# A change to a kernel

A Trainium2 kernel in Tile for eight cores. Each change is traced through the code before it is run; then its result is given, and at the end why.

## The inputs

From the reference program:

~~~python
kernel_name = 'mk_xattn_ffn_d1_seqx_r4_061976'
~~~

The reference program's inputs, by name, type and shape, before any split over the cores:

~~~text
x: bfloat16 [8, 256, 512]
ctx_2048: bfloat16 [8, 256, 512]
L0_xattn_Wq: bfloat16 [512, 512]
L0_xattn_Wk: bfloat16 [128, 512]
L0_xattn_Wv: bfloat16 [128, 512]
L0_xattn_Wfc: bfloat16 [512, 512]
L0_xattn_bfc: bfloat16 [512]
L0_ffn_gate_weight: bfloat16 [8, 512]
L0_ffn_gate_w: bfloat16 [8, 352, 512]
L0_ffn_up_w: bfloat16 [8, 352, 512]
L0_ffn_down_w: bfloat16 [8, 512, 352]
L0_ffn_sh_gate_w: bfloat16 [704, 512]
L0_ffn_sh_up_w: bfloat16 [704, 512]
L0_ffn_sh_down_w: bfloat16 [512, 704]
~~~

## The kernel

This version passes the check below. Parts that the changes do not touch are left out, as marked.

~~~python
from contextlib import ExitStack
import concourse.bass as bass
import concourse.tile as tile
from concourse import mybir
from concourse.libnrt import PhysicalAddress, get_dma_mask_from_physical, logical_to_physical_core_id
from concourse.masks import make_identity
from concourse.kernels.custom_comms.operand import DstId, remote_transfer
BF = mybir.dt.bfloat16
F32 = mybir.dt.float32
ALU = mybir.AluOpType
ACT = mybir.ActivationFunctionType
AX = mybir.AxisListType
ENG = mybir.EngineType
GROUPS = [list(range(8))]
ALL = ("core_a", "core_b", "hbm")
P = 128
FC = [(0, 128), (128, 128), (256, 96)]
OVER = 1e34
VMAX = 1e3
SHIFT = 180.0
NK = 32
LIMIT = 64
PIECES = [(0, 1, 4, 0, 2), (1, 4, 8, 0, 1), (2, 4, 8, 1, 2)]
def input_shard_spec():
    return {
        "x": (ALL, None, None),
        "ctx_2048": (ALL, None, None),
        "L0_ffn_gate_w": (ALL, None, None),
        "L0_ffn_up_w": (ALL, None, None),
        "L0_ffn_down_w": (ALL, None, None),
        "L0_ffn_sh_gate_w": ("hbm", ("core_a", "core_b")),
        "L0_ffn_sh_up_w": ("hbm", ("core_a", "core_b")),
        "L0_ffn_sh_down_w": (("core_a", "core_b"), "hbm"),
    }
def _mask(arm, r):
    first = arm.logical - arm.logical % 8
    src, dst = (logical_to_physical_core_id(first + i, arm.node_id_4, trn_type="TRN2") for i in (r, 0))
    return src, dst, get_dma_mask_from_physical(src, dst)
def kernel(tc: tile.TileContext, ins: dict, outs: list) -> None:
# ... lines 40 to 42 left out
    V, S, G, T = nc.vector, nc.scalar, nc.gpsimd, nc.tensor
    ORDERED = {ENG.PE, ENG.DVE, ENG.Activation}
    with ExitStack() as es:
# ... lines 46 to 51 left out
        xs = big.tile([P, 2, 512], BF, name="xs")
        cs = st0.tile([P, 2, 512], BF, name="cs")
        wk = st0.tile([P, 512], BF, name="wk")
        wq = st0.tile([P, 4, 512], BF, name="wq")
        rx = big.tile([P, 8192], BF, name="rx")
# ... lines 57 to 61 left out
        sgu = stage.tile([P, 2, 3, 128], BF, name="sgu")
# ... lines 63 to 65 left out
        bfc = stage.tile([1, 512], BF, name="bfc")
        rw = stage.tile([8, 512], BF, name="rw")
# ... lines 68 to 73 left out
        nc.sync.dma_start(out=wv, in_=ins["L0_xattn_Wv"][:, :])
        for w, nm in enumerate(("L0_ffn_sh_gate_w", "L0_ffn_sh_up_w")):
            nc.sync.dma_start(out=sgu[:, w, 0:2, :], in_=ins[nm][0:256, :].rearrange("(a p) d -> p a d", p=P))
            nc.sync.dma_start(out=sgu[:96, w, 2, :], in_=ins[nm][256:352, :])
# ... lines 78 to 87 left out
        dummy = st0.tile([P, 512], BF, name="dummy")
        identt = big.tile([P, P], BF, name="ident")
        ident = identt[:]
        Kp = big.tile([P, 8, 256], BF, name="Kp")
        KB = big.tile([P, 8, 4, NK], BF, name="KB")
        Qaug = big.tile([P, 2, 32, 32], BF, name="Qaug")
        selK = st0.tile([P, 8, 4, 32], BF, name="selK")
        shA = stage.tile([P, 1088], BF, name="shA")
        exA = [stage.tile([P, 8 * fn + 512], BF, name=f"exA{j}") for j, (f0, fn) in enumerate(FC)]
        V1 = big.tile([P, 2, 8, 17], BF, name="V1")
        nhalf = big.tile([P, 1], F32, name="nhalf")
        biasK = big.tile([P, 1], F32, name="biasK")
        V.memset(dummy[:], 0.0)
        G.memset(shA[:, 960:1088].bitcast(F32), 0.0)
        make_identity(nc, ident)
        G.memset(nhalf[:], -0.5)
        G.memset(selK[:].rearrange("p a b c -> p (a b c)").bitcast(F32), 0.0)
        G.memset(Qaug[:].rearrange("p a b c -> p (a b c)").bitcast(F32), 0.0)
        G.memset(Qaug[:, :, :, 17], SHIFT)
        G.memset(V1[:], 1.0)
        G.memset(exA[2][:, 768:1280].bitcast(F32), 0.0)
        ln, stats_done = {}, [False, False]
        def ln_stats(src, t, name):
            st = work.tile([P, 6], F32, name=name + "st")
            mv = work.tile([P, 2], F32, name=name + "mv")
            ve = work.tile([P, 1], F32, name=name + "ve")
            rs = work.tile([P, 1], F32, name=name + "rs")
            ln[name, t] = (mv, rs)
            V.bn_stats(out=st[:], in_=src)
            yield
            V.bn_aggr(out=mv[:], in_=st[:])
            yield
            V.tensor_scalar_add(ve[:], mv[:, 1:2], 1e-5)
            G.tensor_tensor(out=rs[:], in0=ve[:], in1=nhalf[:], op=ALU.pow)
        def evac(o, i, eng, scale=None):
            if eng == "v":
                if scale is None:
                    V.tensor_copy(o, i)
                else:
                    V.tensor_scalar_mul(o, i, scale)
            elif eng == "g":
                G.tensor_copy(o, i)
            elif scale is None:
                S.copy(o, i)
            else:
                S.mul(o, i, scale)
        xn = st0.tile([P, 2, 512], BF, name="xn")
        xnT = st0.tile([P, 4, 256], BF, name="xnT")
        cT = stage.tile([P, 4, 256], BF, name="cT")
        wkT = st0.tile([P, 4, P], BF, name="wkT")
        wvT = stage.tile([P, 4, P], BF, name="wvT")
        wqT = st0.tile([P, 4, 512], BF, name="wqT")
        kT = st0.tile([P, 256], BF, name="kT")
        wfcT = big.tile([P, 4, 512], BF, name="wfcT")
        rwT = big.tile([P, 4, 8], BF, name="rwT")
        a_sh = big.tile([P, 8, 1088], BF, name="a_sh")
        a_ex = [big.tile([P, 8, 8 * fn + 512], BF, name=f"a_ex{j}") for j, (f0, fn) in enumerate(FC)]
        QM0 = big.tile([P, 2, 8, 128], BF, name="QM0")
        cc_cm = tc.collective(replica_groups=GROUPS, sems=4,
                              shared_outs=[a_sh[:], a_ex[0][:], a_ex[1][:], a_ex[2][:]])
        cc = cc_cm.__enter__()
        sems = cc.sems
        arrivals = []
        def arrive():
            sem, inc, dst = arrivals.pop(0)
            cc.wait_inc(sem, inc, acquire=[dst])
        def bcast(i, dst, src):
            inc = cc.remote_dma_broadcast_einops(dst, src, remote_sem=sems[i], repeat="R p f -> S p R f")
            arrivals.append((sems[i], inc, dst))
        def tr4(pool, src, dst, n_in=P, n_out=P, eng="v", scale=None, name="pf"):
            pt = pool.tile([P, 4, 128], BF, name=name)
            for k in range(4):
                T.transpose(pt[:n_out, k, 0:n_in], src(k), identt[:n_in, 0:n_in])
            yield
            evac(dst, pt[:n_out, :, 0:n_in], eng, scale)
        def run(g):
            for _ in g:
                pass
        def rows(w, *idx):
            return lambda k: w[idx + (slice(k * 128, (k + 1) * 128),)]
        def qtr(pool, t, c0, n, dst, name="pf", eng="v"):
            pt = pool.tile([P, 4, 128], BF, name=name)
            for c in range(n):
                T.transpose(pt[:, c, :], Qaug[:, t, 4 * (c0 + c):4 * (c0 + c) + 4, :].rearrange("p h s -> p (h s)"), ident)
            yield
            evac(dst, pt[:, 0:n, :], eng)
        SC = {"v": "v", "a": "a", "g": "v"}
        def f_sgu(pool, g):
            pt = pool.tile([P, 2, 352], BF, name="pf")
            for w in range(2):
                for j, (f0, fn) in enumerate(FC):
                    T.transpose(pt[:, w, f0:f0 + fn], sgu[:fn, w, j, :], identt[:fn, 0:fn])
            yield
            evac(shA[:, 0:704].rearrange("p (w f) -> p w f", w=2), pt[:], g)
        def f_sd(pool, g):
            pt = pool.tile([P, 3, 128], BF, name="pf")
            for j, (f0, fn) in enumerate(FC):
                T.transpose(pt[:fn, j, :], sd[:, f0:f0 + fn], ident)
            yield
            evac(shA[:, 704:960].rearrange("p (a d) -> p a d", a=2), pt[:, 0:2, :], "a", 0.5)
            evac(shA[:96, 960:1088], pt[:96, 2, :], "a", 0.5)
            bcast(0, a_sh[:], shA[:])
# ... lines 190 to 194 left out
        def pj(shape):
            npj[0] += 1
            return psT.tile(shape, F32, name=f"st{npj[0] % 4}")
        def kproj(i, eng):
            kp2 = pj([P, 2, 256])
            for j in range(2):
                T.matmul(kp2[:, j, :], selK[:, 2 * i + j, :, :].rearrange("p r s -> p (r s)"), kT[:], start=True, stop=True)
            yield
            if eng == "v":
                V.tensor_scalar_add(Kp[:, 2 * i:2 * i + 2, :], kp2[:], biasK[:])
            else:
                S.activation(Kp[:, 2 * i:2 * i + 2, :], kp2[:], ACT.Identity, bias=biasK[:])
        def kdiag(c):
            for r in range(4):
                sl = slice(32 * r, 32 * r + 17)
                V.tensor_copy(KB[sl, c:c + 4, r, :], Kp[sl, c:c + 4, 0:NK])
        def qproj(t, eng, tile_):
            for k in range(4):
                T.matmul(tile_[:], xnT[:, k, t * 128:(t + 1) * 128], wqT[:, k, :], start=(k == 0), stop=(k == 3))
            yield
            evac(Qaug[:, t, :, 0:16], tile_[:].rearrange("p (h d) -> p h d", d=16), eng)
        def f_xnT(pool, t, g):
            return tr4(pool, rows(xn, slice(None), t), xnT[:, :, t * 128:(t + 1) * 128], eng=g, name="pf")
        def f_norm(t):
            V.tensor_scalar(xn[:, t, :], xs[:, t, :], ln["ln1", t][0][:, 0:1], ln["ln1", t][1][:], ALU.subtract, ALU.mult)
        def f_v(pool, t):
            vps = pool.tile([P, 512], F32, name="pf")
            for k in range(4):
                T.matmul(vps[:, 0:128], cT[:, k, t * 128:(t + 1) * 128], wvT[:, k, :], start=(k == 0), stop=(k == 3))
            yield
            evac(V1[:, t, :, 0:16], vps[:, 0:128].rearrange("p (g d) -> p g d", g=8), "v")
        fills = [lambda p, g: tr4(p, rows(wv, slice(None)), wvT[:], eng=g, name="pf"),
                 lambda p, g: f_v(p, 0), lambda p, g: f_v(p, 1),
                 ]
        def f_gate(pool, j, fn, w, off, g):
            v = exA[j][:, 0:8 * fn].rearrange("p (k w f) -> p k w f", k=4, w=2)
            return tr4(pool, lambda k: w[:fn, j, k * 128:(k + 1) * 128], v[:, :, off, :], n_in=fn, eng=g, name="pf")
        def f_down(pool, j, f0, fn, g):
            yield from tr4(pool, lambda k: dw[:, k, f0:f0 + fn],
                           exA[j][:fn, 8 * fn:8 * fn + 512].rearrange("p (k f) -> p k f", k=4), n_out=fn, eng=SC[g], scale=0.5, name="pf")
            bcast(1 + j, a_ex[j][:], exA[j][:])
        for j, (f0, fn) in enumerate(FC):
            fills += [lambda p, g, j=j, fn=fn: f_gate(p, j, fn, gw, 0, g), lambda p, g, j=j, fn=fn: f_gate(p, j, fn, uw, 1, g),
                      lambda p, g, j=j, f0=f0, fn=fn: f_down(p, j, f0, fn, g)]
        def f_bfcT(pool, g):
            pt = pool.tile([P, 512], F32, name="pf")
            for k in range(4):
                T.matmul(pt[:, k:k + 1], bfc[0:1, k * 128:(k + 1) * 128], onesm[0:1, 0:1], start=True, stop=True)
            yield
            evac(bfcT[:], pt[:, 0:4], "v")
        def f_wg(pool, g):
            pt = pool.tile([P, 512], F32, name="pf")
            ptv = pt[:, 0:32].rearrange("p (i e) -> p i e", i=4)
            for i in range(4):
                for a in range(4):
                    T.matmul(ptv[:, i, :], wfc[:, a, i * 128:(i + 1) * 128], rwT[:, a, :], start=(a == 0), stop=(a == 3))
            yield
            V.tensor_copy(wg32[:], ptv)
            V.tensor_copy(wg[:, 0], wg32[:])
            V.tensor_tensor(out=wg[:, 1], in0=wg32[:], in1=wg[:, 0], op=ALU.subtract)
        def f_L0(pool, g):
            pt = pool.tile([P, 512], F32, name="pf")
            for k in range(4):
                T.matmul(pt[:, 16:24], onesm[:], rwT[:, k, :], start=(k == 0), stop=(k == 3))
            for t in range(2):
                for k in range(4):
                    T.matmul(pt[:, 8 * t:8 * t + 8], xsT[:, k, t * 128:(t + 1) * 128], rwT[:, k, :], start=(k == 0), stop=False)
                for k in range(4):
                    T.matmul(pt[:, 8 * t:8 * t + 8], bfcT[:, k:k + 1].to_broadcast([P, P]), rwT[:, k, :], start=False, stop=(k == 3))
            yield
            V.tensor_copy(L0[:], pt[:, 0:16].rearrange("p (t e) -> p t e", t=2))
            V.tensor_scalar_mul(nsg[:], pt[:, 16:24], -1.0)
        fills += [lambda p, g, a=a: tr4(p, rows(wfc, slice(None), a), wfcT[:, :, a * 128:(a + 1) * 128], eng=g, name="pf") for a in range(4)]
        fills += [lambda p, g: tr4(p, rows(rw, slice(None)), rwT[:], n_in=8, eng=g, name="pf"), f_bfcT,
                  lambda p, g: tr4(p, rows(xs, slice(None), 0), xsT[:, :, 0:128], eng=g, name="pf"),
                  lambda p, g: tr4(p, rows(xs, slice(None), 1), xsT[:, :, 128:256], eng=g, name="pf"), f_wg, f_L0]
        def chain_a(t, pool, name, eng):
            ta = tr4(pool, rows(att, slice(None), t), attT[:, :, t * 128:(t + 1) * 128], eng=eng, name=name)
            next(ta)
            yield "x"
            run(ta)
            yield "x"
            pp = pool.tile([P, 512], F32, name=name)
            for k in range(4):
                T.matmul(pp[:], attT[:, k, t * 128:(t + 1) * 128], wfcT[:, k, :], start=(k == 0), stop=(k == 3))
            lg = pool.tile([P, 512], F32, name=name)
            for k in range(4):
                for p in range(2):
                    T.matmul(lg[:, 0:8], attT[:, k, t * 128:(t + 1) * 128], wg[:, p, k, :],
                             start=(k == 0 and p == 0), stop=(k == 3 and p == 1))
            yield "x"
            V.tensor_tensor(out=x1[:, t, :], in0=pp[:], in1=xb[:, t, :], op=ALU.add)
            z1 = work.tile([P, 8], F32, name="z1")
            V.tensor_tensor(out=z1[:], in0=lg[:, 0:8], in1=L0[:, t, :], op=ALU.add)
            yield
            yield from ln_stats(x1[:, t, :], t, "ln2")
            stats_done[t] = True
            mv, rs = ln["ln2", t]
            z = work.tile([P, 8], F32, name="z")
            ln["z", t] = z
            V.scalar_tensor_tensor(out=z[:], in0=nsg[:], scalar=mv[:, 0:1], in1=z1[:], op0=ALU.mult, op1=ALU.add)
        def chain_pre(t, pool, name, e0, e1):
            yield from chain_a(t, pool, name, e0)
            yield "x"
            yield "x"
            make_h(t, V)
            cb = chain_b(t)
            next(cb)
            yield "x"
            yield "x"
            th = tr4(pool, rows(h, slice(None), t), hT[:, :, t * 128:(t + 1) * 128], eng=e1, name=name)
            next(th)
            yield "x"
            run(th)
            overflow(t)
            yield from cb
        def chain_post(t, pool, name, e1):
            r = rank(t, pool, name)
            next(r)
            yield "x"
            onehot(t, next(r))
            yield "x"
            for k in range(4):
                g = gather(t, k, pool, name, e1[k])
                next(g)
                yield "x"
                run(g)
            yield "x"
            ts = slotsT(t, pool, name, "v")
            next(ts)
            yield "x"
            run(ts)
        def make_h(t, eng):
            mv, rs = ln["ln2", t]
            eng.tensor_scalar(h[:, t, :], x1[:, t, :], mv[:, 0:1], rs[:], ALU.subtract, ALU.mult)
        def chain_b(t):
            mv, rs = ln["ln2", t]
            z = ln["z", t]
            V.tensor_reduce(out=gsb[:, t, 0:4], in_=z[:].rearrange("p (g e) -> p g e", e=2), op=ALU.max, axis=AX.X)
            yield
            g8 = work.tile([P, 8], F32, name="g8")
            V.max(out=g8[:], in_=gsb[:, t, :])
            yield
            pen = work.tile([P, 4], F32, name="pen")
            V.tensor_scalar(pen[:], gsb[:, t, 0:4], g8[:, 1:2], -1e30, ALU.is_lt, ALU.mult)
            le = work.tile([P, 8], F32, name="le")
            V.tensor_scalar(le[:], z[:], g8[:, 0:1], rs[:], ALU.subtract, ALU.mult)
            ex = work.tile([P, 8], F32, name="ex")
            sm = work.tile([P, 1], F32, name="sm")
            S.activation(ex[:], le[:], ACT.Exp, accum_out=sm[:])
            yield
            me = work.tile([P, 8], F32, name="me")
            V.tensor_tensor(out=me[:].rearrange("p (g e) -> p g e", e=2), in0=z[:].rearrange("p (g e) -> p g e", e=2),
                            in1=pen[:].unsqueeze(2).to_broadcast([P, 4, 2]), op=ALU.add)
            yield
            M = work.tile([P, 8], F32, name="Ma")
            for i in range(2):
                m8 = work.tile([P, 8], F32, name=f"m8{i}")
                V.max(out=m8[:], in_=me[:])
                yield
                ix = work.tile([P, 8], mybir.dt.uint32, name=f"ix{i}")
                V.max_index(out=ix[:], in_max=m8[:], in_values=me[:])
                yield
                ixf = work.tile([P, 1], F32, name=f"ixf{i}")
                V.tensor_copy(ixf[:], ix[:, 0:1])
                yield
                if i == 0:
                    V.tensor_scalar(M[:], iota8[:], ixf[:], None, ALU.is_equal)
                    rsm = work.tile([P, 1], F32, name="rsm")
                    V.reciprocal(rsm[:], sm[:])
                    yield
                    me2 = work.tile([P, 8], F32, name="me2")
                    V.scalar_tensor_tensor(out=me2[:], in0=M[:], scalar=-2e30, in1=me[:], op0=ALU.mult, op1=ALU.add)
                    me = me2
                    yield
                else:
                    V.scalar_tensor_tensor(out=Mb[:, t, :], in0=iota8[:], scalar=ixf[:], in1=M[:], op0=ALU.is_equal, op1=ALU.add)
                    yield
            V.scalar_tensor_tensor(out=wt[:, t, :], in0=ex[:], scalar=rsm[:], in1=Mb[:, t, :], op0=ALU.mult, op1=ALU.mult)
        def rank(t, pool, name):
            rk = pool.tile([P, 512], F32, name=name)
            T.matmul(rk[:, 0:8], ltri[:], Mb[:, t, :], start=True, stop=True)
            T.matmul(rk[:, 8:16], onesm[:], Mb[:, t, :], start=True, stop=True)
            T.matmul(rk[:, 16:19], onesm[:], over[:, t, :], start=True, stop=True)
            yield
            rp = work.tile([P, 8], BF, name="rp")
            V.scalar_tensor_tensor(out=rp[:], in0=rk[:, 0:8], scalar=1.0, in1=Mb[:, t, :], op0=ALU.add, op1=ALU.mult)
            V.tensor_scalar(cnt[:, t, 0:8], rk[:, 8:16], 1.0, 64.0, ALU.max, ALU.min)
            V.tensor_reduce(out=cnt[:, t, 8:9], in_=rk[:, 8:19], op=ALU.max, axis=AX.X)
            yield rp
        def overflow(t):
            V.tensor_copy(smx[:, t, 2:3], vmx[:])
            V.tensor_scalar(over[:, t, :], smx[:, t, :], OVER, 256.0, ALU.is_gt, ALU.mult)
        def onehot(t, rp):
            V.tensor_tensor(out=oh[:, t], in0=iota1[:, 0:64].unsqueeze(1).to_broadcast([P, 8, 64]),
                            in1=rp[:].unsqueeze(2).to_broadcast([P, 8, 64]), op=ALU.is_equal)
            G.tensor_tensor(out=ohw[:, t], in0=oh[:, t], in1=wt[:, t, :].unsqueeze(2).to_broadcast([P, 8, 64]), op=ALU.mult)
        def gather(t, k, pool, name, eng):
            pg = pool.tile([P, 512], F32, name=name)
            T.matmul(pg[:], h[:, t, k * 128:(k + 1) * 128], oh[:, t].rearrange("p e s -> p (e s)"), start=True, stop=True)
            yield
            evac(hs[t][:, k, :], pg[:], eng)
        def slotsT(t, pool, name, eng):
            ohf = ohw[:, t].rearrange("p e s -> p (e s)")
            return tr4(pool, lambda k: ohf[:, k * 128:(k + 1) * 128], ohT[:, t], eng=eng, name=name)
        Es, ovs, QM1 = {}, {}, {}
        def stA(i):
            t, c = divmod(2 * i, 8)
            sp = psF.tile([P, 2, 4, NK], F32, name="pf")
            for j in range(2):
                T.matmul(sp[:, j], QM0[:, t, c + j, :], KB[:, c + j], start=True, stop=True)
            V.reduce_max(out=Qaug[:, t, 4 * c:4 * c + 8, 16], in_=sp[:].rearrange("p j r k -> p (j r) k"), axis=AX.X)
        def stB(i):
            t, c = divmod(2 * i, 8)
            QM1[i] = work.tile([P, 2, 128], BF, name="QM1", bufs=3)
            return qtr(psF, t, c, 2, QM1[i][:])
        def stC(i):
            t, c = divmod(2 * i, 8)
            sts = [psT.tile([P, 2, 2, 128], F32, name=f"st{r}") for r in range(4)]
            for j in range(2):
                for kt in range(2):
                    for r in range(4):
                        sl = slice(32 * r, 32 * r + 32)
                        T.matmul(sts[r][:, j, kt, :], Kp[sl, c + j, kt * 128:(kt + 1) * 128], QM1[i][sl, j, :],
                                 start=True, stop=True)
            for r in range(4):
                E = sEp.tile([P, 2, 2, 128], BF, name="E")
                S.activation(E[:], sts[r][:], ACT.Exp, scale=0.25)
                Es[i, r] = E
        def stD(i):
            t, c = divmod(2 * i, 8)
            if c % 4 == 0:
                ovs[i // 2] = psO.tile([P, 16, 17], F32, name="ov")
            ov = ovs[i // 2]
            for r in range(4):
                E = Es.pop((i, r))
# ... lines 431 to 434 left out
            if c % 4 == 2:
                rc = work.tile([P, 16], F32, name="rc")
                V.reciprocal(rc[:], ov[:, :, 16])
                V.tensor_reduce(out=smx[:, t, c // 4:c // 4 + 1], in_=ov[:, :, 16], op=ALU.max, axis=AX.X)
                V.tensor_tensor(out=att[:, t, (c // 4) * 256:(c // 4) * 256 + 256].rearrange("p (h d) -> p h d", d=16),
                                in0=ov[:, :, 0:16], in1=rc[:].unsqueeze(2).to_broadcast([P, 16, 16]), op=ALU.mult)
        def f_vmx(pool, g):
            V.tensor_reduce(out=vmx[:], in_=V1[:].rearrange("p a b c -> p (a b c)"), op=ALU.max, axis=AX.X, apply_absolute_value=True)
            V.tensor_scalar_mul(vmx[:], vmx[:], OVER / VMAX)
            yield
        c0 = chain_pre(0, psF, "pf", "v", "a")
        wvT_, v0_, v1_, *ex, w0, w1, w2, w3, rw_, bf_, xs0, xs1, wg_, l0_ = fills
        q1_ = lambda p, g: qproj(1, g, p.tile([P, 512], F32, name="pf"))
        qm_ = [lambda p, g, i=i: qtr(p, 1, 4 * i, 4, QM0[:, 1, 4 * i:4 * i + 4, :], eng=g) for i in range(2)]
        fills = [wvT_, v0_, v1_, lambda p, g: f_xnT(p, 1, g),
                 q1_, ex[0], ex[1], qm_[0],
# ... lines 451 to 454 left out
        def fill(engs):
            for g in engs:
                if fills:
                    run(fills.pop(0)(psF, g))
        def adv(nd=3):
            for _ in range(nd):
                if next(c0, "x") == "x":
                    return
        FILL = ["vvvv", "vvvv", "vvvv", "vvvvv", "vvvvv", "vvv", "vv", "", ""]
        def step(i):
            def more():
                if i >= LATE:
                    adv()
# ... lines 468 to 485 left out
        LATE = 5
        with tc.manual_schedule(engines=ORDERED):
            pd = psO.tile([P, 512], F32, name="ov")
# ... lines 489 to 553 left out
            stA(1)
        with tc.manual_schedule(engines={ENG.PE, ENG.Pool}):
            step(0)
            step(1)
        st0_cm.__exit__(None, None, None)
        mid = es.enter_context(tc.sbuf_pool(name="mid", bufs=1))
        sA = es.enter_context(tc.sbuf_pool(name="sA", bufs=2))
        onesm = mid.tile([P, P], BF, name="onesm")
        ltri = mid.tile([P, P], BF, name="ltri")
        iotai = mid.tile([P, P], mybir.dt.int32, name="iotai")
        iota1 = mid.tile([P, P], BF, name="iota1")
        iota8 = mid.tile([P, 8], F32, name="iota8")
        gsb = mid.tile([P, 2, 8], F32, name="gsb")
        att = mid.tile([P, 2, 512], BF, name="att")
        attT = mid.tile([P, 4, 256], BF, name="attT")
        xsT = mid.tile([P, 4, 256], BF, name="xsT")
        xb = mid.tile([P, 2, 512], F32, name="xb")
        x1 = mid.tile([P, 2, 512], F32, name="x1")
        h = mid.tile([P, 2, 512], BF, name="h")
        hT = mid.tile([P, 4, 256], BF, name="hT")
        oh = mid.tile([P, 2, 8, 64], BF, name="oh")
        ohw = mid.tile([P, 2, 8, 64], BF, name="ohw")
        ohT = mid.tile([P, 2, 4, P], BF, name="ohT")
        hs = [mid.tile([P, 4, 512], BF, name=f"hs{t}") for t in range(2)]
        wg = mid.tile([P, 2, 4, 8], BF, name="wg")
        wg32 = mid.tile([P, 4, 8], F32, name="wg32")
        bfcT = mid.tile([P, 4], BF, name="bfcT")
        L0 = mid.tile([P, 2, 8], F32, name="L0")
        nsg = mid.tile([P, 8], F32, name="nsg")
        wt = mid.tile([P, 2, 8], BF, name="wt")
        Mb = mid.tile([P, 2, 8], BF, name="Mb")
        cnt = mid.tile([P, 2, 9], mybir.dt.int32, name="cnt")
        vmx = mid.tile([P, 1], F32, name="vmx")
        over = mid.tile([P, 2, 3], BF, name="over")
        cnt8 = mid.tile([P, 1], mybir.dt.int32, name="cnt8")
        smx = mid.tile([P, 2, 3], F32, name="smx")
        fin = mid.tile([P, 2, 512], BF, name="fin")
        def tables():
# ... lines 592 to 598 left out
            for t in range(2):
                G.tensor_tensor(out=xb[:, t, :], in0=xs[:, t, :], in1=bfcB, op=ALU.add)
            G.memset(rx[:, 7904:8192].bitcast(F32), 0.0)
            for c0 in (3072, 4608):
                G.memset(rx[96:128, c0:c0 + 512].bitcast(F32), 0.0)
        with tc.manual_schedule(engines={ENG.PE, ENG.Pool}):
            step(2)
            tables()
            for i in range(3, 9):
                step(i)
        assert not fills
        run(c0)
        ps_cm.close()
        def silu_mul(b):
            gv, uv = (x_[:, 0:384] for x_ in b)
            th = sA.tile([P, 384], F32, name="th")
            S.activation(th[:], gv, ACT.Tanh, scale=0.5)
            yield
            sl = sA.tile([P, 384], F32, name="sl")
            V.scalar_tensor_tensor(out=sl[:], in0=th[:], scalar=1.0, in1=gv, op0=ALU.add, op1=ALU.mult)
            a = sA.tile([P, 384], BF, name="a", bufs=3)
            V.tensor_tensor(out=a[:], in0=uv, in1=sl[:], op=ALU.mult)
            yield a
        def shared_gu(t, hb, b):
            for j in range(3):
                for w in range(2):
                    c0 = w * 352 + j * 128
                    for k in range(4):
                        T.matmul(b[w][:, j * 128:(j + 1) * 128], a_sh[:, 2 * k + hb, c0:c0 + 128], hT[:, k, t * 128:(t + 1) * 128],
                                 start=(k == 0), stop=(k == 3))
        def shared_down(hb, a, acc_, first):
            for j, (f0, fn) in enumerate(FC):
                T.matmul(acc_[:], a[:fn, j * 128:(j + 1) * 128], a_sh[:fn, hb::2, 704 + j * 128:832 + j * 128],
                         start=(first and j == 0), stop=False)
        def pair_gu(t, q, b, sr=None):
            for ei in range(2):
                e = 2 * q + ei
                for j, (f0, fn) in enumerate(FC):
                    for w in range(2):
                        for k in range(4):
                            c0 = k * 2 * fn + w * fn
                            o = b[w][:, (2 * j + ei) * 64:(2 * j + ei) * 64 + 64]
                            i_ = hs[t][:, k, e * 64:(e + 1) * 64]
                            if sr is not None:
                                o, i_ = o.shape_from_register(sr[e]), i_.shape_from_register(sr[e])
                            T.matmul(o, a_ex[j][:, e, c0:c0 + P], i_, start=(k == 0), stop=(k == 3))
        def pair_down(q, a, y):
            for j, (f0, fn) in enumerate(FC):
                for ei in range(2):
                    T.matmul(y[64 * ei:64 * ei + 64, :], a[:fn, (2 * j + ei) * 64:(2 * j + ei) * 64 + 64],
                             a_ex[j][:fn, 2 * q + ei, 8 * fn:8 * fn + 512], start=(j == 0), stop=(j == 2))
        def pair_scatter(t, q, y, acc_, eng, last):
            ys = sA.tile([P, 512], BF, name="ys")
            evac(ys[:], y[:], eng)
            yield
            T.matmul(acc_[:], ohT[:, t, q, :], ys[:], start=False, stop=last)
        with tc.psum_pool(name="psA", bufs=1) as psA, tc.psum_pool(name="psY", bufs=3) as psY, \
                tc.psum_pool(name="psG", bufs=1) as psG, tc.manual_schedule(engines={ENG.Pool}):
            acc = [psA.tile([P, 512], F32, name="acc")]
            gu = [[psG.tile([P, 512], F32, name=f"gu{b}{w}") for w in range(2)] for b in range(2)]
            for b in gu:
                for w in range(2):
                    T.matmul(b[w][:], Kp[:, 0, 0:128], Qaug[:, 0, 0:16, :].rearrange("p h s -> p (h s)"), start=True, stop=True)
            sr = [T.shape_register(e) for e in range(8)]
            def counts(t):
                _, regs = nc.values_load_multi_w_load_instructions(cnt[0:1, t, 0:8], engines=[ENG.PE], min_val=1, max_val=64,
                                                                   skip_runtime_bounds_check_because="clamped to 1..64 when written")
                for i in range(2):
                    T.move_shape(sr[4 * i:4 * i + 4], [[(1, v)] for v in regs[4 * i:4 * i + 4]])
            def chain1():
                yield from chain_pre(1, psY, "py", "v", "a")
                yield "x"
                yield from chain_post(1, psY, "py", "vava")
            c0, c1 = chain_post(0, psY, "py", "vava"), chain1()
            def adv(nd=3):
                for c in (c0, c1):
                    for _ in range(nd):
                        if next(c, "x") == "x":
                            break
            units = [(t, kind, q) for t in range(2) for kind, n in (("s", 2), ("p", 4)) for q in range(n)]
            N = len(units)
            flag = None
            gs, sc = {}, {}
            for n in range(N + 2):
                if n == 0:
                    arrive()
                if n == 2:
                    run(c0)
                    while not stats_done[1] and next(c1, "end") != "end":
                        pass
                    while arrivals:
                        arrive()
                    cc_cm.__exit__(None, None, None)
                    cc = es.enter_context(tc.collective(replica_groups=GROUPS, sems=3, shared_outs=[every]))
                if n < N:
                    t, kind, q = units[n]
                    if (kind, q) == ("p", 0):
                        run((c0, c1)[t])
                        if t == 1:
                            V.tensor_reduce(out=cnt8[:], in_=cnt[:, :, 8], op=ALU.max, axis=AX.X)
                            flag = nc.values_load(cnt8[0:1, :], min_val=0, max_val=1 << 20,
                                                  skip_runtime_bounds_check_because="a sum of counts")
                        counts(t)
                    b = gu[n % 2]
                    if kind == "s":
                        shared_gu(t, q, b)
                    else:
                        pair_gu(t, q, b, sr)
                    gs[n] = silu_mul(b)
                    next(gs[n])
                if 0 <= n - 1 < N:
                    a = next(gs[n - 1])
                adv()
                if n - 2 in sc:
                    for _ in sc.pop(n - 2):
                        pass
                    t2, kind2, q2 = units[n - 2]
                    if q2 == 3:
                        V.tensor_tensor(out=fin[:, t2, :], in0=acc[t2][:], in1=x1[:, t2, :], op=ALU.add)
                        acc.append(psA.tile([P, 512], F32, name="acc") if t2 == 0 else None)
                adv()
                if 0 <= n - 1 < N:
                    t1, kind1, q1 = units[n - 1]
                    if kind1 == "s":
                        shared_down(q1, a, acc[t1], q1 == 0)
                    else:
                        y = psY.tile([P, 512], F32, name="py")
                        pair_down(q1, a, y)
                        sc[n - 1] = pair_scatter(t1, q1, y, acc[t1], "a", q1 == 3)
                        next(sc[n - 1])
                adv()
        def general():
            with tc.psum_pool(name="gS", bufs=1) as gS, tc.psum_pool(name="gT", bufs=2) as gT,                     tc.psum_pool(name="gO", bufs=1) as gO, tc.psum_pool(name="gF", bufs=1) as gF:
                for i in range(16):
                    t, c = divmod(i, 8)
                    for r in range(4):
                        sl = slice(32 * r, 32 * r + 32)
                        sp = gS.tile([P, 512], F32, name=f"gs{r}")
                        T.matmul(sp[:, 0:256], QM0[sl, t, c, :], Kp[sl, c, :], start=True, stop=True)
                        V.reduce_max(out=Qaug[:, t, 4 * c + r:4 * c + r + 1, 16], in_=sp[:, 0:256], axis=AX.X)
                    qm = work.tile([P, 2, 128], BF, name="QM1", bufs=3)
                    run(qtr(gF, t, c, 1, qm[:, 0:1, :]))
                    if c % 4 == 0:
                        ov = gO.tile([P, 16, 17], F32, name="gov")
                    for r in range(4):
                        sl = slice(32 * r, 32 * r + 32)
                        st = gT.tile([P, 2, 128], F32, name="gst")
                        for kt in range(2):
                            T.matmul(st[:, kt, :], Kp[sl, c, kt * 128:(kt + 1) * 128], qm[sl, 0, :], start=True, stop=True)
                        E = sEp.tile([P, 2, 2, 128], BF, name="E")
                        S.activation(E[:, 0], st[:], ACT.Exp, scale=0.25)
                        for kt in range(2):
                            T.matmul(ov[:, 4 * (c % 4) + r, :], E[:, 0, kt, :], V1[:, kt, c, :], start=(kt == 0), stop=(kt == 1))
                    if c % 4 == 3:
                        rc = work.tile([P, 16], F32, name="rc")
                        V.reciprocal(rc[:], ov[:, :, 16])
                        V.tensor_tensor(out=att[:, t, (c // 4) * 256:(c // 4) * 256 + 256].rearrange("p (h d) -> p h d", d=16),
                                        in0=ov[:, :, 0:16], in1=rc[:].unsqueeze(2).to_broadcast([P, 16, 16]), op=ALU.mult)
            with tc.psum_pool(name="gA", bufs=1) as gA, tc.psum_pool(name="gY", bufs=3) as gY:
                acc = gA.tile([P, 512], F32, name="gacc")
                b = [gA.tile([P, 512], F32, name=f"ggu{w}") for w in range(2)]
                for t in range(2):
                    run(chain_a(t, gY, "gy", "v"))
                    make_h(t, V)
                    run(chain_b(t))
                    r = rank(t, gY, "gy")
                    next(r)
                    rpk = mid.tile([P, 8], BF, name=f"rpk{t}")
                    V.tensor_copy(rpk[:], next(r)[:])
                    run(tr4(gY, rows(h, slice(None), t), hT[:, :, t * 128:(t + 1) * 128], name="gy"))
                    for hb in range(2):
                        shared_gu(t, hb, b)
                        *_, a = silu_mul(b)
                        shared_down(hb, a, acc, hb == 0)
                    for lo in range(2):
                        if lo:
                            V.tensor_scalar_add(rpk[:], rpk[:], -64.0)
                        onehot(t, rpk)
                        for k in range(4):
                            run(gather(t, k, gY, "gy", "v"))
                        run(slotsT(t, gY, "gy", "v"))
                        for q in range(4):
                            pair_gu(t, q, b)
                            *_, a = silu_mul(b)
                            y = gY.tile([P, 512], F32, name="gy")
                            pair_down(q, a, y)
                            run(pair_scatter(t, q, y, acc, "v", lo == 1 and q == 3))
                    V.tensor_tensor(out=fin[:, t, :], in0=acc[:], in1=x1[:, t, :], op=ALU.add)
        with tc.If(flag > LIMIT):
            general()
        for arm in tc.SwitchCoreId([ENG.Pool]):
            rank = arm.logical % 8
            if rank:
                src_core, dst_core, mask = _mask(arm, rank)
                pa = PhysicalAddress.from_phys(dst_core)
                for i, r0, r1, t0, t1 in PIECES:
                    if r0 <= rank < r1:
                        cc.remote_dma_fused([remote_transfer(
                            dst_ids=[DstId(rid=pa.rid, pnc=pa.pnc)], dma_engine_mask=mask, remote_sem=cc.sems[i].sem,
                            src=fin[:, t0:t1, :], dst=every[:, rank, t0:t1, :])])
            else:
                cc.wait_entry_barrier(synchronizes=[every])
                for i, r0, r1, t0, t1 in PIECES:
                    n_inc = sum(bin(_mask(arm, r)[2]).count("1") for r in range(r0, r1))
                    cc.wait_inc(cc.sems[i], n_inc, acquire=[every[:, r0:r1, t0:t1, :]])
        nc.sync.dma_start(out=out[0].rearrange("(t p) d -> p t d", p=P), in_=fin[:])
        q = 0
        for i, r0, r1, t0, t1 in PIECES:
            for r in range(r0, r1):
                (nc.scalar, nc.sync)[q % 2].dma_start(out=out[r].rearrange("(t p) d -> p t d", p=P)[:, t0:t1], in_=every[:, r, t0:t1, :])
                q += 1
~~~

## The check

Each version is built for the chip and then run in the instruction-level simulator with its race detector on. The run must end, and the outputs must be finite and agree with the reference within bounds. A version can fail by a data race, a semaphore race, a deadlock, NaN or inf, wrong values, a read of memory that it has not written, or a refusal by the build. The simulator fills memory that was never written with NaN and refuses most reads of bytes that still belong to an earlier tile. Tile gives a tile its slot at its first write; tiles of one tag take their slots in the order in which the code first writes them, while other ready work may be reordered; a deadlock over slots is found when the kernel is built. The race detector takes semaphore waits and drains, with what follows from them, as order. Queue order serves between TensorE's matmuls and transposes, except in the row-tile case below; on another engine it does not order a compute instruction's write after an earlier compute instruction's read, whatever the distance. It also counts as data races, when nothing orders them, two engines on one PSUM bank and 32-partition quadrant, reads included; two matmuls from different row tiles of one tiling mode into one bank and quadrant; and two Pool instructions in which different Q7 cores both read or both write the same 16 partitions, the cores being counted from each operand's start partition. A wait on an engine's compute instruction covers its earlier compute instructions. Most reads of SBUF or PSUM bytes last written under another tensor's name are refused, padding included.

## Change 1, to the kernel above

~~~diff
--- before.py
+++ after.py
@@ -379,8 +379,7 @@
             yield
             rp = work.tile([P, 8], BF, name="rp")
             V.scalar_tensor_tensor(out=rp[:], in0=rk[:, 0:8], scalar=1.0, in1=Mb[:, t, :], op0=ALU.add, op1=ALU.mult)
-            V.tensor_scalar(cnt[:, t, 0:8], rk[:, 8:16], 1.0, 64.0, ALU.max, ALU.min)
-            V.tensor_reduce(out=cnt[:, t, 8:9], in_=rk[:, 8:19], op=ALU.max, axis=AX.X)
+            V.tensor_reduce(out=cnt[:, t:t + 1], in_=rk[:, 8:19], op=ALU.max, axis=AX.X)
             yield rp
         def overflow(t):
             V.tensor_copy(smx[:, t, 2:3], vmx[:])
@@ -393,10 +392,17 @@
             pg = pool.tile([P, 512], F32, name=name)
             T.matmul(pg[:], h[:, t, k * 128:(k + 1) * 128], oh[:, t].rearrange("p e s -> p (e s)"), start=True, stop=True)
             yield
-            evac(hs[t][:, k, :], pg[:], eng)
+            evac(hs[:, k, :, t, :], pg[:].rearrange("p (e s) -> p e s", e=8), eng)
         def slotsT(t, pool, name, eng):
+            rs = slice(64 * t, 64 * t + 64)
+            pt = pool.tile([P, 8, 128], BF, name=name)
+            for e in range(8):
+                T.transpose(pt[rs, e, :], ohw[:, t, e, :], ident)
+            yield
+            evac(ohT[rs], pt[rs], eng)
+        def slotsP(t, pool, name, eng):
             ohf = ohw[:, t].rearrange("p e s -> p (e s)")
-            return tr4(pool, lambda k: ohf[:, k * 128:(k + 1) * 128], ohT[:, t], eng=eng, name=name)
+            return tr4(pool, lambda k: ohf[:, k * 128:(k + 1) * 128], ohP[:], eng=eng, name=name)
         Es, ovs, QM1 = {}, {}, {}
         def stA(i):
             t, c = divmod(2 * i, 8)
@@ -573,8 +579,9 @@
         hT = mid.tile([P, 4, 256], BF, name="hT")
         oh = mid.tile([P, 2, 8, 64], BF, name="oh")
         ohw = mid.tile([P, 2, 8, 64], BF, name="ohw")
-        ohT = mid.tile([P, 2, 4, P], BF, name="ohT")
-        hs = [mid.tile([P, 4, 512], BF, name=f"hs{t}") for t in range(2)]
+        ohT = mid.tile([P, 8, P], BF, name="ohT")
+        ohP = mid.tile([P, 4, P], BF, name="ohP")
+        hs = mid.tile([P, 4, 8, 2, 64], BF, name="hs")
         wg = mid.tile([P, 2, 4, 8], BF, name="wg")
         wg32 = mid.tile([P, 4, 8], F32, name="wg32")
         bfcT = mid.tile([P, 4], BF, name="bfcT")
@@ -582,7 +589,7 @@
         nsg = mid.tile([P, 8], F32, name="nsg")
         wt = mid.tile([P, 2, 8], BF, name="wt")
         Mb = mid.tile([P, 2, 8], BF, name="Mb")
-        cnt = mid.tile([P, 2, 9], mybir.dt.int32, name="cnt")
+        cnt = mid.tile([P, 2], mybir.dt.int32, name="cnt")
         vmx = mid.tile([P, 1], F32, name="vmx")
         over = mid.tile([P, 2, 3], BF, name="over")
         cnt8 = mid.tile([P, 1], mybir.dt.int32, name="cnt8")
@@ -630,41 +637,27 @@
             for j, (f0, fn) in enumerate(FC):
                 T.matmul(acc_[:], a[:fn, j * 128:(j + 1) * 128], a_sh[:fn, hb::2, 704 + j * 128:832 + j * 128],
                          start=(first and j == 0), stop=False)
-        def pair_gu(t, q, b, sr=None):
-            for ei in range(2):
-                e = 2 * q + ei
-                for j, (f0, fn) in enumerate(FC):
-                    for w in range(2):
-                        for k in range(4):
-                            c0 = k * 2 * fn + w * fn
-                            o = b[w][:, (2 * j + ei) * 64:(2 * j + ei) * 64 + 64]
-                            i_ = hs[t][:, k, e * 64:(e + 1) * 64]
-                            if sr is not None:
-                                o, i_ = o.shape_from_register(sr[e]), i_.shape_from_register(sr[e])
-                            T.matmul(o, a_ex[j][:, e, c0:c0 + P], i_, start=(k == 0), stop=(k == 3))
-        def pair_down(q, a, y):
+        def expert_gu(e, b):
             for j, (f0, fn) in enumerate(FC):
-                for ei in range(2):
-                    T.matmul(y[64 * ei:64 * ei + 64, :], a[:fn, (2 * j + ei) * 64:(2 * j + ei) * 64 + 64],
-                             a_ex[j][:fn, 2 * q + ei, 8 * fn:8 * fn + 512], start=(j == 0), stop=(j == 2))
-        def pair_scatter(t, q, y, acc_, eng, last):
+                for w in range(2):
+                    for k in range(4):
+                        c0 = k * 2 * fn + w * fn
+                        T.matmul(b[w][:, j * 128:(j + 1) * 128], a_ex[j][:, e, c0:c0 + P], hs[:, k, e].rearrange("p t s -> p (t s)"),
+                                 start=(k == 0), stop=(k == 3))
+        def expert_down(e, a, y):
+            for j, (f0, fn) in enumerate(FC):
+                T.matmul(y[:], a[:fn, j * 128:(j + 1) * 128], a_ex[j][:fn, e, 8 * fn:8 * fn + 512], start=(j == 0), stop=(j == 2))
+        def expert_scatter(e, y, acc_):
             ys = sA.tile([P, 512], BF, name="ys")
-            evac(ys[:], y[:], eng)
-            yield
-            T.matmul(acc_[:], ohT[:, t, q, :], ys[:], start=False, stop=last)
-        with tc.psum_pool(name="psA", bufs=1) as psA, tc.psum_pool(name="psY", bufs=3) as psY, \
+            evac(ys[:], y[:], "a")
+            yield
+            for t in range(2):
+                rs = slice(64 * t, 64 * t + 64)
+                T.matmul(acc_[t][:], ohT[rs, e, :], ys[rs, :], start=False, stop=(e == 7))
+        with tc.psum_pool(name="psA", bufs=1) as psA, tc.psum_pool(name="psY", bufs=2) as psY, \
                 tc.psum_pool(name="psG", bufs=1) as psG, tc.manual_schedule(engines={ENG.Pool}):
-            acc = [psA.tile([P, 512], F32, name="acc")]
+            acc = [psA.tile([P, 512], F32, name=f"acc{t}") for t in range(2)]
             gu = [[psG.tile([P, 512], F32, name=f"gu{b}{w}") for w in range(2)] for b in range(2)]
-            for b in gu:
-                for w in range(2):
-                    T.matmul(b[w][:], Kp[:, 0, 0:128], Qaug[:, 0, 0:16, :].rearrange("p h s -> p (h s)"), start=True, stop=True)
-            sr = [T.shape_register(e) for e in range(8)]
-            def counts(t):
-                _, regs = nc.values_load_multi_w_load_instructions(cnt[0:1, t, 0:8], engines=[ENG.PE], min_val=1, max_val=64,
-                                                                   skip_runtime_bounds_check_because="clamped to 1..64 when written")
-                for i in range(2):
-                    T.move_shape(sr[4 * i:4 * i + 4], [[(1, v)] for v in regs[4 * i:4 * i + 4]])
             def chain1():
                 yield from chain_pre(1, psY, "py", "v", "a")
                 yield "x"
@@ -675,9 +668,8 @@
                     for _ in range(nd):
                         if next(c, "x") == "x":
                             break
-            units = [(t, kind, q) for t in range(2) for kind, n in (("s", 2), ("p", 4)) for q in range(n)]
+            units = [("s", t, hb) for t in range(2) for hb in range(2)] + [("e", e, 0) for e in range(8)]
             N = len(units)
-            flag = None
             gs, sc = {}, {}
             for n in range(N + 2):
                 if n == 0:
@@ -691,42 +683,54 @@
                     cc_cm.__exit__(None, None, None)
                     cc = es.enter_context(tc.collective(replica_groups=GROUPS, sems=3, shared_outs=[every]))
                 if n < N:
-                    t, kind, q = units[n]
-                    if (kind, q) == ("p", 0):
-                        run((c0, c1)[t])
-                        if t == 1:
-                            V.tensor_reduce(out=cnt8[:], in_=cnt[:, :, 8], op=ALU.max, axis=AX.X)
-                            flag = nc.values_load(cnt8[0:1, :], min_val=0, max_val=1 << 20,
-                                                  skip_runtime_bounds_check_because="a sum of counts")
-                        counts(t)
+                    kind, i, hb = units[n]
                     b = gu[n % 2]
                     if kind == "s":
-                        shared_gu(t, q, b)
+                        shared_gu(i, hb, b)
                     else:
-                        pair_gu(t, q, b, sr)
+                        if i == 0:
+                            run(c1)
+                        expert_gu(i, b)
                     gs[n] = silu_mul(b)
                     next(gs[n])
                 if 0 <= n - 1 < N:
                     a = next(gs[n - 1])
                 adv()
                 if n - 2 in sc:
-                    for _ in sc.pop(n - 2):
-                        pass
-                    t2, kind2, q2 = units[n - 2]
-                    if q2 == 3:
-                        V.tensor_tensor(out=fin[:, t2, :], in0=acc[t2][:], in1=x1[:, t2, :], op=ALU.add)
-                        acc.append(psA.tile([P, 512], F32, name="acc") if t2 == 0 else None)
+                    run(sc.pop(n - 2))
                 adv()
                 if 0 <= n - 1 < N:
-                    t1, kind1, q1 = units[n - 1]
-                    if kind1 == "s":
-                        shared_down(q1, a, acc[t1], q1 == 0)
+                    kind, i, hb = units[n - 1]
+                    if kind == "s":
+                        shared_down(hb, a, acc[i], hb == 0)
                     else:
                         y = psY.tile([P, 512], F32, name="py")
-                        pair_down(q1, a, y)
-                        sc[n - 1] = pair_scatter(t1, q1, y, acc[t1], "a", q1 == 3)
+                        expert_down(i, a, y)
+                        sc[n - 1] = expert_scatter(i, y, acc)
                         next(sc[n - 1])
                 adv()
+            for t in range(2):
+                V.tensor_tensor(out=fin[:, t, :], in0=acc[t][:], in1=x1[:, t, :], op=ALU.add)
+            V.tensor_reduce(out=cnt8[:], in_=cnt[:], op=ALU.max, axis=AX.X)
+            flag = nc.values_load(cnt8[0:1, :], min_val=0, max_val=1 << 20, skip_runtime_bounds_check_because="a sum of counts")
+        def pair_gu(t, q, b):
+            for ei in range(2):
+                e = 2 * q + ei
+                for j, (f0, fn) in enumerate(FC):
+                    for w in range(2):
+                        for k in range(4):
+                            c0 = k * 2 * fn + w * fn
+                            T.matmul(b[w][:, (2 * j + ei) * 64:(2 * j + ei) * 64 + 64], a_ex[j][:, e, c0:c0 + P], hs[:, k, e, t, :],
+                                     start=(k == 0), stop=(k == 3))
+        def pair_down(q, a, y):
+            for j, (f0, fn) in enumerate(FC):
+                for ei in range(2):
+                    T.matmul(y[64 * ei:64 * ei + 64, :], a[:fn, (2 * j + ei) * 64:(2 * j + ei) * 64 + 64],
+                             a_ex[j][:fn, 2 * q + ei, 8 * fn:8 * fn + 512], start=(j == 0), stop=(j == 2))
+        def pair_scatter(q, y, acc_, last):
+            ys = sA.tile([P, 512], BF, name="ys")
+            evac(ys[:], y[:], "v")
+            T.matmul(acc_[:], ohP[:, q, :], ys[:], start=False, stop=last)
         def general():
             with tc.psum_pool(name="gS", bufs=1) as gS, tc.psum_pool(name="gT", bufs=2) as gT,                     tc.psum_pool(name="gO", bufs=1) as gO, tc.psum_pool(name="gF", bufs=1) as gF:
                 for i in range(16):
@@ -776,13 +780,13 @@
                         onehot(t, rpk)
                         for k in range(4):
                             run(gather(t, k, gY, "gy", "v"))
-                        run(slotsT(t, gY, "gy", "v"))
+                        run(slotsP(t, gY, "gy", "v"))
                         for q in range(4):
                             pair_gu(t, q, b)
                             *_, a = silu_mul(b)
                             y = gY.tile([P, 512], F32, name="gy")
                             pair_down(q, a, y)
-                            run(pair_scatter(t, q, y, acc, "v", lo == 1 and q == 3))
+                            pair_scatter(q, y, acc, lo == 1 and q == 3)
                     V.tensor_tensor(out=fin[:, t, :], in0=acc[:], in1=x1[:, t, :], op=ALU.add)
         with tc.If(flag > LIMIT):
             general()
~~~

### Trace

1. The hunks in order.
   - `rank`: the clamped counts go; one `tensor_reduce` writes `cnt[:, t:t + 1]`.
   - `gather`: evacuates to `hs[:, k, :, t, :]`.
   - `slotsT`: eight transposes into `pt[rs, e, :]`, copied to `ohT[rs]`. The new `slotsP` fills `ohP`.
   - Tiles: `ohT` [P,8,P], `ohP` [P,4,P], one `hs` [P,4,8,2,64], `cnt` [P,2].
   - `expert_gu`, `expert_down` and `expert_scatter` replace the pair functions. `psY` goes to 2 buffers, `psA` holds `acc0` and `acc1`; the warm-up matmuls on `gu` and the shape registers go.
   - `units` becomes four shared units (t=0 twice, then t=1 twice), then eight experts. `run(c1)` comes at the first expert; `fin` and `flag` move after the loop.
   - `general`: pair functions without registers, and `slotsP`.

2. PSUM space. `psA` has tags `acc0` and `acc1`, one bank each; `psY` has 2 buffers; `psG` has four tags. 2+2+4 = 8 banks, exactly the eight there are. In `slotsT`, `pt` [P,8,128] in BF takes 2048 bytes, one bank. `general` uses 3 + 3 banks in its second part. All of it fits.

3. SBUF space. `ohT` is 8·128·2 = 2048 bytes, as before; `hs` is 4·8·2·64·2 = 8192, equal to the two old tiles; `ohP` adds 1024 and `cnt` shrinks. Growth is about 1 KiB, and the full total cannot be formed from the printed lines.

4. Slot transposes. Does t=1 write legal partitions? The input `ohw[:, 1, e, :]` is [128,64] and the output `pt[64:128, e, :]` is 64 partitions by 128 columns, starting at 64, a legal column-tile position. The copy `evac(ohT[rs], pt[rs], eng)` reads only the written half. Every run is 128 elements of 2 bytes, even and aligned, so paired half-word writes land in place.

5. The scatter. Could row tiles collide in one bank? t=0 contracts partitions 0..63 into `acc[0]`; t=1 contracts 64..127 into `acc[1]`. The t=0 and t=1 scatters never share a bank. `shared_down` uses 128 or 96 rows, another tiling mode. `start` is true only at `first and j == 0`, once per bank, so the sums accumulate without a second clear. This closes.

6. Removed warm-up on `gu`. Who now writes columns 0..383 before `b[w][:, 0:384]` is read? `shared_gu` writes j·128 to j·128+128 for j=0,1,2, with 128 weight columns, hence all partitions. `expert_gu` covers the same columns with N = 2·64 = 128. No register shortens a write any more, so nothing is left unwritten.

7. Two `py` buffers. Can a slot wait form a cycle? `chain_a` holds `pp` and `lg` together across a yield, filling both. A third `py` tile waits for the read `V.tensor_tensor(out=x1[:, t, :], in0=pp[:], in1=xb[:, t, :], op=ALU.add)`, which needs `pp`, `xb` and nothing from a later `py` tile. Likewise `y` is evacuated before its generator yields. PE and Vector work is not held to code order here (only Pool is). No cycle is visible.

8. Now the moved reads: the t=1 shared units. Previously `units` put t=1's first shared unit at n=6; now `units[2] = ("s", 1, 0)`. Its `shared_gu(1, 0, b)` reads `hT[:, k, 128:256]`. Who has written those bytes by then? The only writer ahead of `general` is `chain_pre(1, ...)` inside `c1`: `th = tr4(... hT[:, :, t * 128:(t + 1) * 128] ...)`, and its copy happens only at `run(th)`.

9. The yields of `c1` before that copy, by the printed lines:
   - 1 "x" after `next(ta)`; 2 "x" after `run(ta)`; 3 "x" after the `pp` and `lg` matmuls.
   - 4 plain after `z1`; 5 and 6 plain in `ln_stats`.
   - Then `stats_done[1] = True`, `z`, and 7 "x"; 8 "x".
   - `make_h`, `next(cb)`, 9 "x"; 10 "x".
   - `next(th)`, 11 "x"; the twelfth resumption does `run(th)`.

10. Advances. Each loop trip calls `adv()` three times, all after the trip's `shared_gu`; one `adv` resumes `c1` at most three times and breaks at "x".
   - n=0: yield 1, yield 2, yield 3.
   - n=1: yields 4, 5, 6; then 7; then 8.
   So on entering n=2, `c1` stands at yield 8, before `make_h(1, V)` even.

11. Does the block at n=2 catch it up? `run(c0)` finishes only `chain_post(0)`. The loop `while not stats_done[1] and next(c1, "end") != "end"` sees `stats_done[1]` already true and resumes nothing. The `arrive()` calls and the collective's exit do not touch `hT`. Next comes `kind == "s"`, and `shared_gu(1, 0, b)` with no `run(c1)`: that call sits in the else branch, under `if i == 0`, first reached at n=4.

12. Could the copy still precede the read? The n=2 advances take `c1` to 9, 10 and 11; at n=3 `shared_gu(1, 1, b)` reads the same half again, and only the first advance after it performs `run(th)`. Tile derives dependencies from traced code order, so the later copy becomes a write after these reads, never their producer. Even if hidden lines of `chain_a` added yields, `c1` would be no further, since the n=2 loop stops once the statistics are done.

13. What the bytes hold. `hT` is a `mid` tile opened after `st0_cm.__exit__`; only its t=0 half was filled, by the earlier `chain_pre(0, ...)`. Columns 128..255 of each k are unwritten under that name: either NaN fill or bytes left from a closed pool's tile. This is certain on every schedule.

14. Remaining places. `cnt` is written for t=0 and t=1 before `cnt8` reads it after the loop. `hs` for both t is complete after `run(c0)` and `run(c1)` before `expert_gu(0, b)`. In `general`, `slotsP` writes `ohP` before `pair_scatter`. These close.

15. Weighing. No build refusal, slot cycle or bank conflict was found. The one fault is the read of the second half of `hT` by the t=1 shared units, at n=2 and n=3, ahead of its first write. It is certain, and should stop the run as a read of unwritten or foreign bytes before NaN could reach an output.

Verdict before the run: it reads memory that it has not written, or goes out of bounds (chance of passing: 3 in 100).

### Result

The version read memory that it had not written, or went out of bounds.

~~~text
concourse.bass_interp.WorkerFailure: Worker process crashed during simulation: 1 (exit code 1), 3 (exit code 1), 5 (exit code 1), 6 (exit code 1), 8 (exit code 1)
Worker 1 raised RuntimeError: Attempt to read data for sbuf tensor hT_505 (id: 72) accessed memory that's potentially conflicting with
- wqT_167 (line 139, id: 32)
(The other workers' errors are in this exception's `raised`, and on stderr.)
~~~

## Trying a fix

Steps 8 to 13 found this fault. The message's `hT_505` is `hT`, whose second half still lies over `wqT_167`, a tile of the closed `st0` pool. A repair must carry `c1` past `run(th)` before `shared_gu(1, 0, b)`; a flag beside `stats_done` marks that point.

~~~diff
--- before.py
+++ after.py
@@ -107,5 +107,5 @@
         G.memset(V1[:], 1.0)
         G.memset(exA[2][:, 768:1280].bitcast(F32), 0.0)
-        ln, stats_done = {}, [False, False]
+        ln, stats_done, hT_done = {}, [False, False], [False, False]
         def ln_stats(src, t, name):
             st = work.tile([P, 6], F32, name=name + "st")
@@ -307,4 +307,5 @@
             yield "x"
             run(th)
+            hT_done[t] = True
             overflow(t)
             yield from cb
@@ -687,4 +688,6 @@
                     b = gu[n % 2]
                     if kind == "s":
+                        while not hT_done[i] and next(c1, "end") != "end":
+                            pass
                         shared_gu(i, hb, b)
                     else:
~~~

At n=2 the loop now resumes `c1` through `make_h` and `run(th)`, so both t=1 shared units read written bytes; for t=0 the flag is already set. No space is added, and the stretch has no Pool instruction. The `py` order keeps one transpose tile there, with two buffers enough. The remaining risk is a fault that the stopped run hid, most likely around the 64-row scatters into `acc` or the hidden lines; it seems small. Chance of passing: 84 in 100.

The patched version passed the check.

The run confirms that the two t=1 shared units and everything that it executed after them now pass the check; the patched version was not run on a chip. The patch cures the fault: the copy into `hT` is traced before its reads, and `c1` is pulled forward only to its first yield after that copy. It gives up tracing `make_h(1, V)` and the transposes behind the n=2 unit's matmuls. The printed code shows no other place to mend.

## Why change 1 failed

Tile takes dependencies in traced order, so a unit may read a tile only after the code that fills it has been traced. Before the change, t=1's shared units came at n=6 and n=7, after more advances of `c1`; moved to n=2 and n=3, they lost that distance, and no `run(c1)` stood before them.

A chip would be harmed too: by the code, the matmuls would multiply bytes that are not t=1's normalised rows (not run).

The trace in hindsight. The forecast before the first run was right. Steps 8 to 13 decided it, and steps 10 to 12 hold as counted. Step 5's "another tiling mode" was not contradicted: the check counts only row tiles of one tiling mode as a race, and the patched version keeps those lines.

Step 10 rests on `chain_a`, printed in full here. The result settles step 13's doubt: the bytes were an earlier tile's, not NaN fill.

To carry over. When a change reorders work units that consume tiles filled by hand-advanced generators, count the yields reached before each unit's first read and check that the filling copy is already traced.
